# A change to a kernel

A Trainium2 kernel in raw Bass. Each change is traced through the code before it is run; then its result is given, and at the end why.

## The inputs

From the reference program:

~~~python
kernel_name = 'mk_perceiver_d4_seqx_r8_7ef273'
~~~

The reference program's inputs, by name, type and shape:

~~~text
x: float32 [64, 32, 128]
ctx_1024: float32 [64, 257, 128]
L0_xattn_W1: float32 [128, 128]
L0_xattn_b1: float32 [128]
L0_xattn_W2: float32 [128, 128]
L0_xattn_b2: float32 [128]
L0_xattn_gamma: float32 [128]
L0_xattn_beta: float32 [128]
L0_attn_A_log: float32 [128, 16]
L0_attn_D_param: float32 [128]
L0_attn_W_delta: float32 [128, 128]
L0_attn_b_delta: float32 [128]
L0_attn_W_B: float32 [128, 16]
L0_attn_W_C: float32 [128, 16]
L0_attn_W_router: float32 [128, 4]
L0_attn_Wg: float32 [4, 128, 256]
L0_attn_Wu: float32 [4, 128, 256]
L0_attn_Wd: float32 [4, 256, 128]
L0_attn_wn_exp: float32 [4, 256]
L0_attn_norm_w: float32 [128]
L0_ffn_router_w: float32 [128, 4]
L0_ffn_router_b: float32 [4]
L0_ffn_wq: float32 [4, 128, 128]
L0_ffn_bq: float32 [4, 128]
L0_ffn_wk: float32 [4, 128, 128]
L0_ffn_bk: float32 [4, 128]
L0_ffn_wv: float32 [4, 128, 128]
L0_ffn_bv: float32 [4, 128]
L0_ffn_wo: float32 [4, 128, 128]
L0_ffn_bo: float32 [4, 128]
L1_xattn_edge_index: int32 [2, 16]
L1_xattn_Wq: float32 [128, 128]
L1_xattn_bq: float32 [128]
L1_xattn_Wk: float32 [128, 128]
L1_xattn_bk: float32 [128]
L1_xattn_Wv: float32 [128, 128]
L1_xattn_bv: float32 [128]
L1_attn_w_q: float32 [128, 128]
L1_attn_w_k: float32 [128, 128]
L1_attn_w_v: float32 [128, 128]
L1_attn_w_o: float32 [128, 128]
L1_ffn_w12: float32 [8, 256, 128]
L1_ffn_w3: float32 [8, 128, 128]
L1_ffn_shared_w1: float32 [512, 128]
L1_ffn_shared_w2: float32 [512, 128]
L1_ffn_shared_w3: float32 [128, 512]
L1_ffn_router_w: float32 [8, 128]
L1_ffn_expert_bias: float32 [8]
L2_xattn_hW: float32 [128, 128]
L2_xattn_hb: float32 [128]
L2_xattn_cW: float32 [128, 128]
L2_xattn_cb: float32 [128]
L2_xattn_qW: float32 [128, 128]
L2_xattn_qb: float32 [128]
L2_xattn_kW: float32 [128, 128]
L2_xattn_kb: float32 [128]
L2_xattn_vW: float32 [128, 128]
L2_xattn_vb: float32 [128]
L2_xattn_oW: float32 [128, 128]
L2_xattn_ob: float32 [128]
L2_attn_wq: float32 [128, 128]
L2_attn_bq: float32 [128]
L2_attn_wk: float32 [128, 128]
L2_attn_bk: float32 [128]
L2_attn_wv: float32 [128, 128]
L2_attn_bv: float32 [128]
L2_attn_wo: float32 [128, 128]
L2_attn_bo: float32 [128]
L2_ffn_gate_w: float32 [16, 128]
L2_ffn_w1: float32 [16, 128, 512]
L2_ffn_w2: float32 [16, 512, 128]
L3_xattn_ln1_g: float32 [128]
L3_xattn_ln1_b: float32 [128]
L3_xattn_ln2_g: float32 [128]
L3_xattn_ln2_b: float32 [128]
L3_xattn_Wq: float32 [128, 1024]
L3_xattn_Wkv: float32 [128, 2048]
L3_xattn_Wo: float32 [1024, 128]
L3_attn_w_qkvw: float32 [128, 512]
L3_attn_w_out: float32 [128, 128]
L3_ffn_ln1_g: float32 [128]
L3_ffn_ln1_b: float32 [128]
L3_ffn_ln2_g: float32 [128]
L3_ffn_ln2_b: float32 [128]
L3_ffn_Wq: float32 [128, 128]
L3_ffn_Wk: float32 [128, 128]
L3_ffn_Wv: float32 [128, 128]
L3_ffn_Wo: float32 [128, 128]
L3_ffn_Wg: float32 [128, 8]
L3_ffn_W1: float32 [8, 128, 512]
L3_ffn_b1: float32 [8, 512]
L3_ffn_W2: float32 [8, 512, 128]
L3_ffn_b2: float32 [8, 128]
~~~

## The kernel

This version passes the check below. Parts that the changes do not touch are left out, as marked.

~~~python
from contextlib import ExitStack
import numpy as np
import concourse.bass as bass
from concourse import mybir
F32 = mybir.dt.float32
BF16 = mybir.dt.bfloat16
I32 = mybir.dt.int32
ALU = mybir.AluOpType
ACT = mybir.ActivationFunctionType
AXX = mybir.AxisListType.X
P = 128
NB, S, D = 64, 32, 128
NTOK = NB * S
NT = NTOK // P
BT = P // S
# ... lines 16 to 19 left out
H, HD = 16, 8
HG = 4
NG = H // HG
# ... lines 23 to 56 left out
    layer, _, work = name.partition("_")
# ... lines 58 to 61 left out
        self.tally, self.engine, self.count, self.seen, self.n = tally, engine, {}, {}, 0
    def done(self, name, key, by=1):
        t, sem = self.tally, f"{self.engine}_{work_of(name)}"
        self.count[sem] = self.count.get(sem, 0) + by
        assert not t.dry or (name, key) not in t.at, (name, key)
        t.at[name, key] = sem, self.count[sem]
        return t.sem(sem), by
    def step(self):
        self.n += 1
        return self.done(f"{self.engine}_step", self.n)
    def prev(self):
        return f"{self.engine}_step", self.n
    def due(self, *events):
        out = {}
        for event in events:
            if event is None:
                continue
            name, key = event
            if any(isinstance(k, int) and k < 0 for k in (key if isinstance(key, tuple) else (key,))):
                continue
            sem, value = ("any", 1) if self.tally.dry else self.tally.at[event]
            if value > max(self.seen.get(sem, 0), out.get(sem, 0)):
                out[sem] = value
        if self.tally.dry:
            return []
        self.seen.update(out)
        return [(self.tally.sem(sem), value) for sem, value in out.items()]
# ... lines 89 to 91 left out
    def take(self, *shape, parts=P):
        n = int(np.prod(shape))
        lo = self.at
        self.at += n
        assert self.at <= self.hi, ("region full", self.at, self.hi)
        ap = self.arena[0:parts, lo:lo + n]
        if len(shape) == 2:
            ap = ap.rearrange("p (a b) -> p a b", a=shape[0])
        if len(shape) == 3:
            ap = ap.rearrange("p (a b c) -> p a b c", a=shape[0], b=shape[1])
        return ap
# ... lines 103 to 126 left out
    return sum(w for _, w in pack)
# ... lines 128 to 133 left out
def spread(ap, shape, *axes):
    for ax in axes:
        ap = ap.unsqueeze(ax)
    return ap.broadcast_to(shape)
# ... lines 138 to 149 left out
        self.PS = stack.enter_context(nc.psum_tensor("PS", [P, 8, 512], F32))
# ... lines 151 to 155 left out
        self.C = columns(CONST_PACK, self.const_words)
# ... lines 157 to 175 left out
def norm_stats_dve(e, T, tag, q, src, eps, small, ready=None, twice=False, by_act=False, key=None):
# ... lines 177 to 197 left out
    e.reciprocal(s1, s0).then_inc(*T.step())
# ... lines 199 to 204 left out
def norm_apply_dve(e, T, tag, q, dst, src, small, gamma=None, beta=None, twice=False, key=None):
# ... lines 206 to 228 left out
def norm_dve(e, T, tag, dst, src, eps, small, ready=None, gamma=None, beta=None, twice=False):
# ... lines 230 to 241 left out
def norm_pool(e, T, g, tag, small, twice=False, qs=range(NQ)):
# ... lines 243 to 246 left out
    norm_pool(e, T, g, tag, small, qs=(q,))
# ... lines 248 to 266 left out
    for _ in range(n):
# ... lines 268 to 272 left out
def cols_pe(e, T, g, tag, src, free, banks, ready=None, warm=(0, 0, 0, 0), qs=range(NQ)):
# ... lines 274 to 283 left out
        free[b] = cols(tag, q)
# ... lines 285 to 291 left out
def cols_act(e, T, g, tag, dst, banks, by_position=False, qs=range(0, NQ, 2)):
    for q in qs:
# ... lines 294 to 296 left out
        e.copy(o, i).then_inc(*T.done("cols_act", (tag, q)))
def cols_dve(e, T, g, tag, dst, banks, by_position=False, qs=range(1, NQ, 2)):
# ... lines 299 to 303 left out
def lin_pe(e, T, g, tag, w_, src, free, banks, ready, qs=range(NQ)):
# ... lines 305 to 310 left out
        free[b] = lin(tag, q)
def lin_act(e, T, g, tag, dst, banks, bias=None, qs=range(0, NQ, 2)):
    n = dst.shape[0]
    for q in qs:
# ... lines 315 to 317 left out
        if bias is None:
            e.copy(o, i).then_inc(*T.done("lin_act", (tag, q)))
        else:
            e.activation(o, i, ACT.Identity, bias=bias).then_inc(*T.done("lin_act", (tag, q)))
def lin_dve(e, T, g, tag, dst, banks, bias=None, qs=range(1, NQ, 2)):
# ... lines 323 to 339 left out
    free[b] = after
# ... lines 341 to 347 left out
    free[b] = ("shift", tag)
# ... lines 349 to 352 left out
def soft_dve(e, T, tag, x, n, small):
# ... lines 354 to 363 left out
    e.reciprocal(small, small).then_inc(*T.step())
# ... lines 365 to 406 left out
def rows_to_x_dve(e, T, g, tag, b, q, bias=None, tmp=None):
# ... lines 408 to 428 left out
        norm_pool(e, T, self.g, self.n, self.g.small, qs=(q,))
    def start_dve(self, e, T, by_position=False):
# ... lines 431 to 437 left out
    def start_pe(self, e, T, free, fill=None):
# ... lines 439 to 443 left out
        cols_pe(e, T, g, self.n, g.XN, free, range(4), warm=warm, qs=range(NQ - 1))
        if fill is not None:
            fill()
        cols_pe(e, T, g, self.n, g.XN, free, range(4), warm=warm, qs=(NQ - 1,))
    def start_act(self, e, T, by_position=False):
# ... lines 449 to 458 left out
class CrossAttention:
# ... lines 460 to 465 left out
    def __init__(self, g, tag, room, qT, scale, O, slots, shift=None, unread=0, turned=False):
# ... lines 467 to 472 left out
        self.pT = [room.take(2 * P) for _ in range(2)]
# ... lines 474 to 500 left out
    def pe(self, e, T, free, ready, more, steps, idle, first=None):
        g, tag, PS = self.g, self.tag, self.g.PS
# ... lines 503 to 566 left out
    def act(self, e, T, more, steps, first=None):
        g, tag, PS = self.g, self.tag, self.g.PS
# ... lines 569 to 574 left out
        def keys_out(i):
            for w in T.due(("x_key_turn", (tag, i)), ("x_scores", (tag, i - 3))):
                e.wait_ge(*w)
            e.copy(self.kT[i % 3], PS[:, self.TURN_BANK, :]).then_inc(*T.done("x_kT_act", (tag, i)))
# ... lines 579 to 584 left out
        for i in range(steps):
# ... lines 586 to 589 left out
            if i < NT:
                for w in T.due(("x_turned", (tag, i)), ("x_sum", (tag, i - 2))):
                    e.wait_ge(*w)
                e.copy(self.pT[i % 2], PS[:, 3, 0:2 * P]).then_inc(*T.done("x_pT", (tag, i)))
# ... lines 594 to 599 left out
    def dve(self, e, T, more, steps):
        tag, PS = self.tag, self.g.PS
# ... lines 602 to 617 left out
        def output(i):
# ... lines 619 to 621 left out
            e.reciprocal(st[:, 3:4], st[:, 2:3]).then_inc(*T.step())
# ... lines 623 to 644 left out
        room = g.room(0)
# ... lines 646 to 661 left out
        g, W, free = self.g, self.g.W, dict.fromkeys(range(8))
# ... lines 663 to 690 left out
        cols_act(e, T, g, 0, g.XT, self.COLS, qs=(0,))
# ... lines 692 to 774 left out
class L0Attn(Layer):
# ... lines 776 to 781 left out
        room = g.room(1)
# ... lines 783 to 785 left out
        self.rest = [room.take(QW) for _ in range(2)]
# ... lines 787 to 819 left out
        g, PS, SN, E, F = self.g, self.g.PS, self.SN, self.E, self.F
        W, free = g.W, dict.fromkeys(range(8))
# ... lines 822 to 912 left out
    def act(self, e, T):
        g, PS, SN, E = self.g, self.g.PS, self.SN, self.E
# ... lines 915 to 919 left out
        def prepare(q, k):
            c, r = cut(q), self.rest[q % 2]
            if k == 0:
                for w in T.due(("a0_bc", q)):
                    e.wait_ge(*w)
                e.copy(parts[0:96, c], PS[0:96, self.MB, :]).then_inc(*T.done("a0_high", q))
            if k == 2:
                for w in T.due(("a0_rest", q)):
                    e.wait_ge(*w)
                e.copy(parts[32:64, c], r[32:64]).then_inc(*T.step())
                e.copy(parts[64:96, c], r[64:96]).then_inc(*T.done("a0_middle", q))
# ... lines 931 to 934 left out
            if k == 4:
# ... lines 936 to 940 left out
                e.copy(parts[64:96, c], r[64:96]).then_inc(*T.done("a0_parts", q))
# ... lines 942 to 956 left out
        for i in range(self.STEPS):
# ... lines 958 to 969 left out
            if q is not None:
                for w in T.due(("a0_yturned", q)):
                    e.wait_ge(*w)
                e.copy(quarter(self.acc, q), four(PS[:, self.DB, :])).then_inc(*T.done("a0_acc", q))
# ... lines 974 to 1039 left out
    def dve(self, e, T):
        g, PS, SN, E, F = self.g, self.g.PS, self.SN, self.E, self.F
# ... lines 1042 to 1045 left out
        def prepare(q, k):
            c, r = cut(q), self.rest[q % 2]
# ... lines 1048 to 1074 left out
        def route(q, part):
# ... lines 1076 to 1091 left out
            e.reciprocal(soft, soft).then_inc(*T.step())
# ... lines 1093 to 1121 left out
            e.reciprocal(soft, soft).then_inc(*T.step())
# ... lines 1123 to 1128 left out
        for i in range(self.STEPS):
# ... lines 1130 to 1177 left out
            if n is not None:
                q, x = self.place(n)
                rows = slice(4 * q, 4 * q + 4)
# ... lines 1181 to 1202 left out
class HeadAttention:
    def __init__(self, g, tag, room, qT, kT, ready, xT, wv, scale, OT, *, key_mask=None, block=None, softcap=None,
                 bias_col=None, bias_row=None, repeated=None, keepall=False):
        self.g, self.tag, self.qT, self.kT, self.ready, self.xT = g, tag, qT, kT, ready, xT
        self.wv, self.scale, self.OT, self.key_mask, self.block = wv, scale, OT, key_mask, block
        self.softcap, self.bias_col, self.bias_row, self.repeated = softcap, bias_col, bias_row, repeated
        self.keepall = keepall
        self.kB = [room.take(BT * HG * S) for _ in range(3)]
        if repeated is None:
            self.xR = [room.take(BT * HG * S) for _ in range(3)]
        self.pr = [room.take(H, S) for _ in range(NT if keepall else 3)]
        self.pT = [room.take(NG * P) for _ in range(2)]
        self.vB = [room.take(BT * D) for _ in range(3)]
        self.mx, self.sm = room.take(NT, H), room.take(NT, H)
        self.rest = room
    def output(self, q):
        return "h_out", (self.tag, 4 * q + 3)
    def score_bank(self, i):
        return NG * (i % 2) if self.keepall else 0
    def tile(self, i):
        return self.repeated[i] if self.repeated is not None else self.xR[i % 3]
    def pe_scores(self, e, T, free, i):
        g, PS, at0 = self.g, self.g.PS, self.score_bank(i)
        for w in T.due(*free_of(free, at0), ("h_keys", (self.tag, i)), *self.ready(i // 4)):
            e.wait_ge(*w)
        for n in range(NG):
            r = slice(S * n, S * n + S)
# ... lines 1230 to 1233 left out
        for n in range(NG if self.key_mask is not None else 0):
            k = e.matmul(PS[:, at0 + n, 0:P], self.block, spread(self.key_mask(i), [P, HG, S], 1), start=False, stop=True)
        k.then_inc(*T.done("h_scores", (self.tag, i)))
        free[at0] = ("h_less" if self.softcap is None else "h_tanh"), (self.tag, i)
        for n in range(1, NG):
            free[at0 + n] = free[at0]
    def pe_values(self, e, T, free, i):
        PS, b, x = self.g.PS, 4 + i % 2, self.tile(i)
# ... lines 1242 to 1246 left out
        free[b] = ("h_biased" if self.bias_row is not None else "h_masked"), (self.tag, i)
    def pe_turn(self, e, T, free, i):
        PS, p = self.g.PS, self.pr[i % len(self.pr)].rearrange("p (g h) k -> p g (h k)", g=NG)
        for w in T.due(free[6], ("h_normal", (self.tag, i))):
            e.wait_ge(*w)
        for n in range(NG):
            k = e.transpose(PS[:, 6, P * n:P * n + P], p[:, n, :], self.g.C["ident"])
        k.then_inc(*T.done("h_turned", (self.tag, i)))
        free[6] = ("h_pT", (self.tag, i))
    def pe_average(self, e, T, free, i):
        PS = self.g.PS
        for w in T.due(free[7], ("h_pT", (self.tag, i)), ("h_masked", (self.tag, i))):
            e.wait_ge(*w)
        for j in range(BT):
            for n in range(NG):
                k = e.matmul(PS[S * n:S * n + S, 7, S * j:S * j + S], self.vB[i % 3][:, D * j + S * n:D * j + S * n + S],
                             self.pT[i % 2][:, P * n + S * j:P * n + S * j + S], start=True, stop=True)
        k.then_inc(*T.done("h_average", (self.tag, i)))
        free[7] = ("h_out", (self.tag, i))
    def pe(self, e, T, free, fill=None):
# ... lines 1267 to 1276 left out
    def dve_less(self, e, T, i):
        g, tag, at0 = self.g, self.tag, self.score_bank(i)
        sc = g.PS[:, at0:at0 + NG, 0:P].rearrange("p g (h k) -> p g h k", h=HG)
        p = self.pr[i % len(self.pr)]
        if self.softcap is None:
            m4 = self.mx[:, i, :].rearrange("p (g h) -> p g h", g=NG)
# ... lines 1283 to 1287 left out
            e.tensor_tensor(p.rearrange("p (g h) k -> p g h k", g=NG), sc, spread(m4, [P, NG, HG, S], 3),
                            ALU.subtract).then_inc(*T.done("h_less", (tag, i)))
        else:
            for w in T.due(("h_tanh", (tag, i))):
                e.wait_ge(*w)
            e.scalar_tensor_tensor(out=p, in0=p, scalar=self.softcap, in1=spread(g.C["causal"], [P, H, S], 1),
# ... lines 1294 to 1299 left out
            e.tensor_tensor(p, p, spread(self.mx[:, i, :], [P, H, S], 2), ALU.subtract).then_inc(*T.done("h_less", (tag, i)))
    def dve_values(self, e, T, i):
        tag = self.tag
        v = self.vB[i % 3].rearrange("p (g h d) -> p g h d", h=HG, d=HD)
        own = spread(spread(self.g.C["rowmask"], [P, BT * NG, HG], 1), [P, BT * NG, HG, HD], 3)
# ... lines 1305 to 1307 left out
        if self.bias_row is None:
            e.tensor_tensor(v, src.rearrange("p (g h d) -> p g h d", h=HG, d=HD), own,
                            ALU.mult).then_inc(*T.done("h_masked", (tag, i)))
        else:
            e.tensor_tensor(four(self.vB[i % 3]), four(src), spread(self.bias_row, [P, BT, D], 1),
# ... lines 1313 to 1316 left out
    def dve(self, e, T, fill=None):
        tag = self.tag
        for i in range(NT + 2):
            if 0 <= i - 1 < NT:
# ... lines 1321 to 1326 left out
                e.reciprocal(sm, sm).then_inc(*T.done("h_total", (tag, i - 1)))
# ... lines 1328 to 1332 left out
    def act_repeat(self, e, T, i):
        d4 = self.tile(i).rearrange("p (b h k) -> p b h k", b=BT, h=HG)
# ... lines 1335 to 1338 left out
        e.copy(d4, spread(x3, [P, BT, HG, S], 2)).then_inc(
            *T.done("h_repeated", (self.tag if self.repeated is None else "shared", i)))
    def act_exp(self, e, T, i):
        tag, p = self.tag, self.pr[i % len(self.pr)]
        if self.softcap is not None:
            sc = self.g.PS[:, 0:NG, 0:P].rearrange("p g (h k) -> p g h k", h=HG)
            for n in range(NG):
                for w in T.due(("h_scores", (tag, i)), ("h_turned", (tag, i - 3))):
                    e.wait_ge(*w)
                k = e.activation(p.rearrange("p (g h) k -> p g h k", g=NG)[:, n], sc[:, n], ACT.Tanh,
                                 scale=self.scale / self.softcap)
# ... lines 1350 to 1352 left out
        if self.softcap is None:
# ... lines 1354 to 1356 left out
    def act_turned(self, e, T, i):
        for w in T.due(("h_turned", (self.tag, i)), ("h_average", (self.tag, i - 2))):
            e.wait_ge(*w)
        e.copy(self.pT[i % 2], self.g.PS[:, 6, :]).then_inc(*T.done("h_pT", (self.tag, i)))
    def act_out(self, e, T, i):
        o, ps = self.OT[:, P * i:P * i + P], self.g.PS[:, 7, 0:P]
        for w in T.due(("h_average", (self.tag, i))):
            e.wait_ge(*w)
        if self.bias_col is None:
            e.copy(o, ps).then_inc(*T.done("h_out", (self.tag, i)))
        else:
            e.activation(o, ps, ACT.Identity, bias=self.bias_col).then_inc(*T.done("h_out", (self.tag, i)))
    def act(self, e, T, fill=None):
# ... lines 1370 to 1383 left out
    def pool_keys(self, e, T, i):
        src = self.kT[:, P * i:P * i + P].rearrange("p (b k) -> p b k", b=BT)
        dst = self.kB[i % 3].rearrange("p (b h k) -> p b h k", b=BT, h=HG)
        for w in T.due(*self.ready(i // 4), ("h_scores", (self.tag, i - 3))):
            e.wait_ge(*w)
        for b in range(BT):
            k = e.tensor_tensor(dst[:, b], spread(src[:, b, :], [P, HG, S], 1), spread(self.g.C["headmask"], [P, HG, S], 2),
                                ALU.mult)
        k.then_inc(*T.done("h_keys", (self.tag, i)))
    def pool_normal(self, e, T, i, ready):
        p = self.pr[i % len(self.pr)]
        for w in T.due(ready):
            e.wait_ge(*w)
        e.tensor_tensor(p, p, spread(self.sm[:, i, :], [P, H, S], 2), ALU.mult).then_inc(*T.done("h_normal", (self.tag, i)))
    def pool_start(self, e, T):
        self.pool_keys(e, T, 0)
        self.pool_keys(e, T, 1)
    def pool(self, e, T):
        for i in range(NT + 2):
            if 0 <= i - 1 < NT:
                self.pool_normal(e, T, i - 1, ("h_total", (self.tag, i - 1)))
# ... lines 1405 to 1411 stand in the diff
        self.N = len(parts) * NT
# ... lines 1413 to 1421 stand in the diff
        return "h_out", (self.tag, NT * x + 4 * q + 3)
    def done(self, m):
        x, i = divmod(m - 6, NT)
        return (x, i // 4) if i % 4 == 0 and 0 <= x < len(self.parts) else None
    def pe(self, e, T, free, more):
        g, tag, PS = self.g, self.tag, self.g.PS
        def scores(m):
            (qT, kT, ready, keys, wv, mask), i = self.part(m)
            for w in T.due(*free_of(free, 0), ("h_keys", (tag, m)), *ready(i // 4)):
                e.wait_ge(*w)
            for n in range(NG):
                r = slice(S * n, S * n + S)
# ... lines 1434 to 1437 left out
            for n in range(NG if mask is not None else 0):
                k = e.matmul(PS[:, n, 0:P], self.block, spread(mask(i), [P, HG, S], 1), start=False, stop=True)
            k.then_inc(*T.done("h_scores", (tag, m)))
            for n in range(NG):
                free[n] = ("h_less" if self.softcap is None else "h_tanh"), (tag, m)
        def values(m):
            wv, i = self.parts[m // NT][4].rearrange("p (n h d) -> p h n d", n=NG, h=HG), m % NT
            for w in T.due(free[4]):
                e.wait_ge(*w)
            for j in range(BT):
                for h in range(HG):
                    k = e.matmul(PS[S * h:S * h + S, 4, S * j:S * j + S].rearrange("p (n d) -> p n d", n=NG),
                                 self.xT[:, P * i + S * j:P * i + S * j + S], wv[:, h], start=True, stop=True)
            k.then_inc(*T.done("h_values", (tag, m)))
            free[4] = ("h_masked", (tag, m))
        def turn(m):
            p = self.pr[m % 3].rearrange("p (g h) k -> p g (h k)", g=NG)
            for w in T.due(free[6], ("h_exp", (tag, m))):
                e.wait_ge(*w)
            for n in range(NG):
                k = e.transpose(PS[:, 6, P * n:P * n + P], p[:, n, :], g.C["ident"])
# ... lines 1459 to 1479 stand in the diff
            if m >= self.N:
                idle_pe(e, T, g, free, 0, 1)
            more(m)
            if 0 <= m - 2 < self.N:
                average(m - 2)
    def dve(self, e, T, more):
        g, tag, PS = self.g, self.tag, self.g.PS
        def less(m):
            sc = PS[:, 0:NG, 0:P].rearrange("p g (h k) -> p g h k", h=HG)
            m4 = self.mx[m % 3].rearrange("p (g h) -> p g h", g=NG)
            for w in T.due(("h_scores", (tag, m))):
                e.wait_ge(*w)
            e.tensor_reduce(m4, sc, AXX, ALU.max).then_inc(*T.step())
            for w in T.due(T.prev(), ("h_turned", (tag, m - 3))):
                e.wait_ge(*w)
# ... lines 1495 to 1507 stand in the diff
                e.wait_ge(*w)
            e.tensor_tensor(self.pT[m % 2].rearrange("p (a q) -> p a q", q=S), PS[:, 6, :].rearrange("p (a q) -> p a q", q=S),
                            spread(g.C["causal"], wide, 1), ALU.mult).then_inc(*T.done("h_pT", (tag, m)))
        for m in range(self.N + 3):
            if m < self.N and self.softcap is None:
                less(m)
            if 0 <= m - 1 < self.N and self.softcap is not None:
                turned(m - 1)
            if 0 <= m - 2 < self.N:
                divide(m - 2)
            more(m)
# ... lines 1519 to 1532 stand in the diff
                    for w in T.due(("h_scores", (tag, m)), ("h_turned", (tag, m - 3))):
                        e.wait_ge(*w)
# ... lines 1535 to 1544 stand in the diff
                e.copy(self.pT[(m - 1) % 2], PS[:, 6, :]).then_inc(*T.done("h_pT", (tag, m - 1)))
            more(m)
    def pool(self, e, T, more, first=None, then=None):
        tag = self.tag
        def keys(m):
            (qT, kT, queries, ready, wv, mask), i = self.part(m)
            src = kT[:, P * i:P * i + P].rearrange("p (b k) -> p b k", b=BT)
            dst = self.kB[m % 3].rearrange("p (b h k) -> p b h k", b=BT, h=HG)
            for w in T.due(*ready(i // 4), ("h_scores", (tag, m - 3))):
                e.wait_ge(*w)
            for b in range(BT):
                k = e.tensor_tensor(dst[:, b], spread(src[:, b, :], [P, HG, S], 1), spread(self.g.C["headmask"], [P, HG, S], 2),
# ... lines 1557 to 1563 stand in the diff
        keys(0)
        keys(1)
        if then is not None:
            then()
        for m in range(self.N + 3):
            if m + 2 < self.N:
                keys(m + 2)
            more(m)
class L0Ffn(Layer):
    n, E, unread = 2, 4, 8
    def __init__(self, g):
        self.g = g
        E, W = self.E, g.W
        room = g.room(2)
        self.qT, self.OT = [g.XN.rearrange("p t d -> p (t d)"), room.take(NTOK)], room.take(NTOK)
# ... lines 1579 to 1586 left out
        self.heads = HeadStream(g, "f0", late, [
            (self.qT[x % 2], self.kT[x % 2], lambda q, x=x: [self.made(0, x, q), ("f0_mask", x)],
             lambda q, x=x: [self.made(1, x, q)], W["f0_wv"][:, self.of(x)], lambda i, x=x: self.diag[x][:, i, :]) for x in range(E)], g.XT, 0.5, self.OT, self.block)
        self.room = Region(g.arena, room.at, room.hi)
    def of(self, x):
        return slice(D * x, D * x + D)
# ... lines 1593 to 1604 left out
    def pe(self, e, T):
        g, W, E, free = self.g, self.g.W, self.E, dict.fromkeys(range(8))
# ... lines 1607 to 1611 left out
        def project(x, k, q, banks):
            name, dst, w_, b_ = self.projection(k, x)
            lin_pe(e, T, g, (name, x), w_, g.XT, free, banks, lambda q: [cols(2, q)], qs=(q,))
# ... lines 1615 to 1618 left out
        b = self.heads.BANK
# ... lines 1620 to 1624 left out
        free[b] = ("f0_bias", 0)
        def more(m):
# ... lines 1627 to 1629 left out
            if self.heads.done(m) is not None:
                x, q = self.heads.done(m)
                rows_pe(e, T, g, ("f0_o", x), self.OT, W["f0_wo"][:, self.of(x)], q, b, free, [self.heads.output(x, q)],
                        ("f0_biased", 4 * x + q))
        self.heads.pe(e, T, free, more)
    def act(self, e, T):
        g = self.g
        self.start_act(e, T)
        def project(x, k, q, banks):
            name, dst, w_, b_ = self.projection(k, x)
# ... lines 1640 to 1644 left out
        def more(m):
            if self.piece(m) is not None:
                project(*self.piece(m), (self.heads.BANK,))
# ... lines 1648 to 1666 left out
    def dve(self, e, T):
# ... lines 1668 to 1675 left out
        def project(x, k, q, banks):
            name, dst, w_, b_ = self.projection(k, x)
# ... lines 1678 to 1695 left out
        def more(m):
            if m == 0:
                for w in T.due(("f0_bias_out", 0)):
                    e.wait_ge(*w)
                e.tensor_tensor(self.bias, four(g.PS[:, self.heads.BANK, :]), W["f0_bo"].rearrange("p (x d) -> p x d", x=E),
# ... lines 1701 to 1703 left out
            if self.piece(m) is not None:
                project(*self.piece(m), (self.heads.BANK,))
            if self.heads.done(m) is not None:
# ... lines 1707 to 1710 left out
                e.tensor_tensor(self.tmp[o % 2], four(g.PS[:, self.heads.BANK, :]), spread(self.bias[:, x, :], [P, 4, D], 1),
# ... lines 1712 to 1730 left out
        room = g.room(3)
# ... lines 1732 to 1739 left out
        g, W, free = self.g, self.g.W, dict.fromkeys(range(8))
# ... lines 1741 to 1794 left out
        room = g.room(6)
# ... lines 1796 to 1804 left out
        g, W, free = self.g, self.g.W, dict.fromkeys(range(8))
# ... lines 1806 to 1814 left out
        free[7] = ("x2_kc", 0)
# ... lines 1816 to 1911 left out
        PS, b, hT, x = self.g.PS, self.bank(n), self.hT[n % 2], self.places[n][0]
# ... lines 1913 to 1919 left out
        free[b] = ("e_weighed", (self.tag, n))
# ... lines 1921 to 1935 left out
class L1Attn(Layer):
    n = 4
    KINDS = ("k", "q")
    def __init__(self, g):
        self.g = g
        room = g.room(4)
        self.dst = [room.take(NTOK), room.take(NTOK)]
        self.rows, self.ms = [room.take(NT, D) for _ in range(2)], [room.take(NT, H) for _ in range(2)]
        self.squares = [room.take(4 * H, HD) for _ in range(2)]
        self.OT = room.take(NTOK)
        self.heads = HeadStream(g, 4, room, [(self.dst[1], self.dst[0], lambda q: [cols("a1_q", q)], lambda q: [cols("a1_k", q)],
                                              g.W["a1_wvT"], None)], g.XT, float(1.0 / np.sqrt(np.float32(HD))), self.OT,
                                softcap=50.0)
# ... lines 1949 to 1958 left out
    def pe(self, e, T):
        g, W, free = self.g, self.g.W, dict.fromkeys(range(8))
# ... lines 1961 to 1968 left out
        def more(m):
            b = self.heads.BANK
# ... lines 1971 to 1976 left out
    def act(self, e, T):
        g = self.g
        self.start_act(e, T)
        for n in range(2 * NQ + 1):
            if n < 2 * NQ:
# ... lines 1982 to 1987 left out
                e.copy(quarter(self.rows[n % 2], q), four(ps)).then_inc(*T.done("a1_rows", n))
            if n:
# ... lines 1990 to 1992 left out
                e.activation(mq, mq, ACT.Sqrt, scale=1.0 / HD, bias=g.C["eps_root"]).then_inc(*T.done("a1_sqrt", n - 1))
# ... lines 1994 to 1999 left out
    def pool(self, e, T):
        def normal(pieces):
            for n in pieces:
# ... lines 2003 to 2005 left out
                e.tensor_tensor(r, r, spread(self.mean_squares(n), [P, 4 * H, HD], 2), ALU.mult).then_inc(*T.done("a1_normal", n))
# ... lines 2007 to 2011 left out
    def dve(self, e, T):
        g = self.g
        self.start_dve(e, T)
        for n in range(2 * NQ + 1):
# ... lines 2016 to 2020 left out
            if n:
# ... lines 2022 to 2024 left out
                e.reciprocal(mq, mq).then_inc(*T.done("a1_root", n - 1))
# ... lines 2026 to 2037 left out
class L1Ffn(Layer):
# ... lines 2039 to 2042 left out
        room = g.room(5)
        self.sc, self.sel, self.work = room.take(NT, E), room.take(NT, E), room.take(NT, E)
        self.room = Region(g.arena, room.at, room.hi)
# ... lines 2046 to 2061 left out
    def pe(self, e, T):
        g, W, free = self.g, self.g.W, dict.fromkeys(range(8))
# ... lines 2064 to 2069 left out
        before = None
        for part, n, at in self.order:
            x, q = part.places[n]
            for f in range(part.n_hidden):
                k = at + f
                b = 2 * (k % 3)
                for b, w_, name, after in zip((b, b + 1), self.weights(x, f), ("f1_gate", "f1_up"), ("f1_silu", "f1_hidden")):
                    for w in T.due(free[b], cols(5, q)):
                        e.wait_ge(*w)
                    e.matmul(g.PS[:, b, :], w_, g.XT[:, cut(q)], start=True, stop=True).then_inc(*T.done(name, k))
# ... lines 2080 to 2087 left out
    def act(self, e, T):
        g = self.g
        self.start_act(e, T)
        for q in (0, 2):
            for w in T.due(("rows_out", ("f1_r", q))):
                e.wait_ge(*w)
            e.copy(quarter(self.sc, q), four(g.PS[:, 4 + q, 0:4 * self.E])).then_inc(*T.done("f1_logit_act", q))
# ... lines 2095 to 2113 left out
    def dve(self, e, T):
# ... lines 2115 to 2125 left out
        e.reciprocal(sc, sc).then_inc(*T.step())
# ... lines 2127 to 2135 left out
        before = None
# ... lines 2137 to 2155 left out
class L2Attn(Layer):
# ... lines 2157 to 2161 left out
        room = g.room(7)
        self.qT, self.kT, self.OT = room.take(NTOK), room.take(NTOK), room.take(NTOK)
# ... lines 2164 to 2170 left out
        g, W, h, free = self.g, self.g.W, self.heads, dict.fromkeys(range(8))
# ... lines 2172 to 2178 left out
        for b, src, ready, name, after in ((0, h.mx.rearrange("p t h -> p (t h)"), ("h_less", (7, NT - 1)), "a2_best_turned", "a2_best"),
                                           (1, self.sel.rearrange("p a s -> p (a s)"), ("a2_sel", 0), "a2_sel_turned", "a2_chosen")):
# ... lines 2181 to 2218 left out
    def dve(self, e, T):
# ... lines 2220 to 2236 left out
        e.reciprocal(h.sm, h.sm).then_inc(*T.done("a2_sel", 0))
# ... lines 2238 to 2245 left out
class L2Ffn(Layer):
# ... lines 2247 to 2254 left out
        room = g.room(8)
        room.hi -= L3Cross.EARLY
        self.back, self.slot, self.gate = room.take(NT, D), room.take(NT).bitcast(I32), room.take(NT)
# ... lines 2258 to 2262 left out
        self.room = Region(g.arena, room.at, room.hi)
# ... lines 2264 to 2266 left out
        self.before = [room.take(NT, E), room.take(NT, E)]
# ... lines 2268 to 2301 left out
        g, W, E, CAP, HC, free = self.g, self.g.W, self.E, self.CAP, self.HC, dict.fromkeys(range(8))
# ... lines 2303 to 2310 left out
        free[0] = ("f2_place", 0)
# ... lines 2312 to 2341 left out
        self.after.free = free
    def act(self, e, T):
        g, E = self.g, self.E
        self.start_act(e, T)
        for q in (0, 2):
            for w in T.due(("rows_out", ("f2_r", q))):
                e.wait_ge(*w)
            e.copy(quarter(self.probs, q), four(g.PS[:, 4 + q, 0:4 * E])).then_inc(*T.done("f2_logit_act", q))
        soft_act(e, T, 8, self.probs)
        self.after.act_products(e, T)
        for a in (0, 2, 4):
            for w in T.due(("f2_turned", a)):
                e.wait_ge(*w)
            e.copy(self.sT[:, 512 * a:512 * a + 512], g.PS[:, 1 + a, :]).then_inc(*T.done("f2_sT_act", a))
# ... lines 2356 to 2361 left out
    def pool(self, e, T):
        g, t = self.g, self.g.t
        self.start_pool(e, T)
        e.memset(self.back, 0.0).then_inc(*T.done("f2_cleared", 0))
# ... lines 2366 to 2405 left out
        before, other = self.before
# ... lines 2407 to 2461 left out
class L3Cross(Layer):
# ... lines 2463 to 2468 left out
        room = Region(g.arena, g.MID_LO, g.MID_HI)
# ... lines 2470 to 2476 left out
        room = Region(g.arena, ARENA - self.EARLY, ARENA)
# ... lines 2478 to 2480 left out
        room = Region(g.arena, g.MID_HI + self.SKIP, ARENA - self.EARLY)
# ... lines 2482 to 2484 left out
        self.pT = [room.take(2, NH * S) for _ in range(3)]
# ... lines 2486 to 2564 left out
        W, PS = self.g.W, self.g.PS
# ... lines 2566 to 2575 left out
    def act_products(self, e, T):
        for n in range(8):
# ... lines 2578 to 2582 left out
            else:
                e.copy(o, ps).then_inc(*T.done("x3_folded", n))
# ... lines 2585 to 2645 left out
    def key_var_early(self, e, T, i):
        mean, var, less = self.key_mean(e, T, i)
        e.tensor_scalar(less, mean, -1.0, None, ALU.mult).then_inc(*T.step())
        e.tensor_scalar(var, var, 1e-5, None, ALU.add).then_inc(*T.done("k3_var", i))
    def key_var(self, e, T, i):
        mean, var, less = self.key_mean(e, T, i)
        e.tensor_tensor(less, self.own("minus").broadcast_to([P, BT * 2]), mean, ALU.mult).then_inc(*T.step())
# ... lines 2653 to 2669 left out
    def pe(self, e, T):
        g, W, PS, NH, NS, UL, free = self.g, self.g.W, self.g.PS, self.NH, self.NS, self.UL, self.free
        for w in T.due(free[6], ("x3_last", 0)):
            e.wait_ge(*w)
        e.transpose(PS[:, 6, 0:NB], self.last, g.C["ident"][0:NB, 0:NB]).then_inc(*T.done("x3_last_turned", 0))
        free[6] = ("x3_lastT", 0)
# ... lines 2676 to 2775 left out
    def act(self, e, T):
        g, PS, NS, UL = self.g, self.g.PS, self.NS, self.UL
# ... lines 2778 to 2785 left out
        def queries(i, k, b):
# ... lines 2787 to 2789 left out
            e.copy(o, ps).then_inc(*T.done("k3_query_act", (i, k)))
# ... lines 2791 to 2812 left out
        for n in range(NB + BT - 1):
# ... lines 2814 to 2816 left out
            if n < NB:
                for w in T.due(("k3_wturned", (n, 0)), ("k3_chunks", n - 3)):
                    e.wait_ge(*w)
                e.copy(self.pT[n % 3][:, 0, :], PS[:, 4, :]).then_inc(*T.done("k3_pT_act", n))
            if n + 1 < NB:
                exps(n + 1, (2, 3))
            if n >= 3 and n % 2 and n - 2 < NB:
                for m in (n - 3, n - 2):
# ... lines 2825 to 2827 left out
                    e.copy(o, ps).then_inc(*T.done("k3_oT_act", m))
# ... lines 2829 to 2832 left out
            if n < NB and n % 2:
# ... lines 2834 to 2836 left out
                e.copy(self.p3[m % 2], PS[:, 4, :]).then_inc(*T.done("k3_p3", m))
# ... lines 2838 to 2868 left out
    def dve(self, e, T):
        g, W, PS, NS, UL, UP = self.g, self.g.W, self.g.PS, self.NS, self.UL, self.UP
# ... lines 2871 to 2908 left out
        def normal(n):
            st = self.st[:, n % 2]
            for k in (0, 2):
# ... lines 2912 to 2914 left out
                e.reciprocal(over, st[:, 4 + k:6 + k]).then_inc(*T.step())
# ... lines 2916 to 2925 left out
        for n in range(NB + BT - 1):
            i, j = divmod(n, BT)
            if n < NB:
# ... lines 2929 to 2933 left out
                e.tensor_copy(self.pT[n % 3][:, 1, :], PS[:, 5, :]).then_inc(*T.done("k3_pT_dve", n))
# ... lines 2935 to 2955 left out
class L3Attn(Layer):
# ... lines 2957 to 2960 left out
    PASSES_AT = {0: (("first", 0), ("second", 0)), 1: (("sums", 0), ("first", 1)), 2: (("second", 1), ("sums", 1)),
# ... lines 2962 to 2969 left out
    def __init__(self, g):
        self.g = g
        NP, NU = self.NP, self.NU
# ... lines 2973 to 2982 left out
        room = Region(g.arena, g.MID_LO, L3Cross.last_words(g))
        self.pa, self.pb = [[room.take(self.JE, n2)] for _ in range(2)]
        self.pa.append(room.take(self.JE, n2))
        room = Region(g.arena, g.MID_HI + L3Cross.SKIP, g.spare.lo)
# ... lines 2987 to 2990 left out
        room = Region(g.arena, ARENA - L3Cross.EARLY, ARENA - L3Ffn.EARLY)
# ... lines 2992 to 3028 left out
    def rest(self, table):
# ... lines 3030 to 3059 left out
    def turn_pe(self, e, T, free, t, b):
# ... lines 3061 to 3063 left out
        e.transpose(g.PS[:, b, 0:P], g.XN[:, t % 2, :], g.C["ident"]).then_inc(*T.done("m3_xturned", t))
        free[b] = ("m3_xT", t)
    def features_pe(self, e, T, free, q, k, b):
        g, w_ = self.g, self.g.W["a3_w"]
# ... lines 3068 to 3082 left out
    def pe(self, e, T):
# ... lines 3084 to 3107 left out
        def subtract(u):
            w_ = 2 * NP
# ... lines 3110 to 3142 left out
    def turned_act(self, e, T, t, b):
# ... lines 3144 to 3148 left out
        e.copy(o, self.g.PS[:, b, 0:P].rearrange("p (b h r) -> p b h r", b=nb, r=2)).then_inc(*T.done("m3_xT", t))
    def features_act(self, e, T, q, k, b):
        for w in T.due(("m3_z_out", (q, k)), ("m3_mixed", self.NU * (q - 2) + self.NU - 1)):
            e.wait_ge(*w)
        e.copy(self.z[q % 2][:, 4 * k:4 * k + 4, :], four(self.g.PS[:, b, :])).then_inc(*T.done("m3_z_act", (q, k)))
# ... lines 3154 to 3165 left out
    def act(self, e, T):
        g, PS = self.g, self.g.PS
        fence_before(e, T, self.n)
        def turned_back(q, b):
            for w in T.due(("m3_back_turned", q)):
                e.wait_ge(*w)
            e.copy(self.yT[q], PS[:, b, :]).then_inc(*T.done("m3_yT", q))
# ... lines 3173 to 3234 left out
    def pool(self, e, T):
        fence_before(e, T, self.n)
        features = [("m3_z_act", (self.LAST, 2)), ("m3_z_dve", (self.LAST, 3))]
        rest = [(what, self.unit(u)) for several in self.rest(self.PASSES_AT) for what, u in several]
# ... lines 3239 to 3281 left out
    def mix_dve(self, e, T, U, sums):
# ... lines 3283 to 3285 left out
        e.reciprocal(total, total).then_inc(*T.step())
# ... lines 3287 to 3308 left out
    def dve(self, e, T):
# ... lines 3310 to 3326 left out
        def weigh(u):
# ... lines 3328 to 3333 left out
            e.reciprocal(total, total).then_inc(*T.step())
# ... lines 3335 to 3385 left out
class L3Ffn(Layer):
# ... lines 3387 to 3489 left out
    def pe(self, e, T):
# ... lines 3491 to 3542 left out
        def turn(k):
# ... lines 3544 to 3546 left out
            e.transpose(g.PS[:, b, 0:P], self.x[k % self.SLOTS][:, 0:D], C["ident"]).then_inc(*T.done("f3_turned", k))
# ... lines 3548 to 3573 left out
    def act(self, e, T):
# ... lines 3575 to 3579 left out
        def turned(q):
# ... lines 3581 to 3583 left out
            e.copy(quarter(self.rows[1], q)[:, :, 0:D], quarter(self.rows[0], q)[:, :, 0:D]).then_inc(*T.done("f3_parts", q))
# ... lines 3585 to 3594 left out
        for q in range(NQ):
            for w in T.due(("f3_gates_turned", q)):
                e.wait_ge(*w)
            e.copy(self.wT[:, cut(q)], g.PS[0:self.E, 4 + q, :]).then_inc(*T.done("f3_wT", q))
# ... lines 3599 to 3648 left out
    def pick(self, e, T, q):
# ... lines 3650 to 3678 left out
        e.tensor_tensor(quarter(self.both, q), quarter(self.sel[0], q), quarter(self.sel[1], q), ALU.add).then_inc(*T.step())
        for j in range(4 * q, 4 * q + 4):
            for w in T.due(T.prev()):
                e.wait_ge(*w)
            e.tensor_tensor(self.run[:, j + 1, :], self.run[:, j, :], self.both[:, j, :], ALU.add).then_inc(*T.step())
# ... lines 3684 to 3686 left out
    def spot(self, e, T, q):
# ... lines 3688 to 3708 left out
        e.reciprocal(g1, self.den).then_inc(*T.step())
# ... lines 3710 to 3748 left out
    def dve(self, e, T):
# ... lines 3750 to 3764 left out
        def more(m):
            if self.heads.done(m) is not None:
# ... lines 3767 to 3770 left out
                e.tensor_tensor(x, four(g.PS[:, self.heads.BANK, :]), x, ALU.add).then_inc(*T.done("f3_second", q))
# ... lines 3772 to 3809 left out
        for q in range(NQ):
            x = quarter(g.X, q)
            for c in range(self.K):
                for w in T.due((f"f3_back{q}", (q, 1)), T.prev()):
                    e.wait_ge(*w)
                e.tensor_tensor(x, x, quarter(self.back[c], q), ALU.add).then_inc(*(T.done("f3_final", q) if c else T.step()))
# ... lines 3816 to 4001 left out
~~~

## The check

Each version is built for the chip and then run in the instruction-level simulator with its race detector on. The run must end, and the outputs must be finite and agree with the reference within bounds. A version can fail by a data race, a semaphore race, a deadlock, NaN or inf, wrong values, a read of memory that it has not written, or a refusal by the build. The simulator fills memory that was never written with NaN and refuses most reads of bytes that still belong to an earlier tile.

## Change 1, to the kernel above

~~~diff
--- before.py
+++ after.py
@@ -1405,7 +1405,7 @@
             if i + 2 < NT:
                 self.pool_keys(e, T, i + 2)
 class HeadStream:
-    BANK = 5
+    BANK, WIDE = 5, S + HG
     def __init__(self, g, tag, room, parts, xT, scale, OT, block=None, softcap=None):
         self.g, self.tag, self.parts, self.xT, self.scale, self.OT, self.block = g, tag, parts, xT, scale, OT, block
         self.softcap = softcap
@@ -1413,9 +1413,10 @@
         self.kB = [room.take(BT * HG * S) for _ in range(3)]
         self.pr = [room.take(H, S) for _ in range(3)]
         self.pT = [room.take(NG * P) for _ in range(2)]
-        self.vB = [room.take(BT * D) for _ in range(3)]
+        self.vB = [room.take(BT * NG * self.WIDE) for _ in range(3)]
         self.mx = [room.take(H) for _ in range(3)]
-        self.rest = [room.take(P) for _ in range(2)]
+        self.rest = [room.take(H) for _ in range(2)]
+        self.mean = [room.take(P) for _ in range(2)]
     def part(self, m):
         return self.parts[m // NT], m % NT
     def output(self, x, q):
@@ -1459,21 +1460,26 @@
             k.then_inc(*T.done("h_turned", (tag, m)))
             free[6] = ("h_pT", (tag, m))
         def average(m):
-            v, p = self.vB[m % 3], self.pT[m % 2]
+            v, p, w_ = self.vB[m % 3], self.pT[m % 2], self.WIDE
             for w in T.due(free[7], ("h_pT", (tag, m)), ("h_masked", (tag, m)), ("h_cleared", tag)):
                 e.wait_ge(*w)
             for j in range(BT):
                 for n in range(NG):
-                    r = slice(S * n, S * n + S)
-                    k = e.matmul(PS[r, 7, S * j:S * j + S], v[:, D * j + S * n:D * j + S * n + S],
-                                 p[:, P * n + S * j:P * n + S * j + S], start=True, stop=True)
-            for n in range(NG):
-                k = e.matmul(PS[S * n:S * n + S, 7, P:2 * P], g.C["headsum"], p[:, P * n:P * n + P], start=True, stop=True)
+                    a = NG * j + n
+                    k = e.matmul(PS[S * j:S * j + S, 7, w_ * n:w_ * n + w_], p[:, P * n + S * j:P * n + S * j + S],
+                                 v[:, w_ * a:w_ * a + w_], start=True, stop=True)
             k.then_inc(*T.done("h_average", (tag, m)))
             free[7] = ("h_out", (tag, m))
+        def back(m):
+            for w in T.due(("h_mean", (tag, m))):
+                e.wait_ge(*w)
+            e.transpose(PS[:, 7, 2 * P:3 * P], self.mean[m % 2], g.C["ident"]).then_inc(*T.done("h_back", (tag, m)))
         for m in range(self.N + 3):
             if m < self.N:
                 scores(m)
+            if 0 <= m - 3 < self.N:
+                back(m - 3)
+            if m < self.N:
                 values(m)
             if 0 <= m - 1 < self.N:
                 turn(m - 1)
@@ -1495,13 +1501,16 @@
             e.tensor_tensor(self.pr[m % 3].rearrange("p (g h) k -> p g h k", g=NG), sc, spread(m4, [P, NG, HG, S], 3),
                             ALU.subtract).then_inc(*T.done("h_less", (tag, m)))
         def divide(m):
-            rest, i = self.rest[m % 2], m % NT
+            rest, both = self.rest[m % 2], PS[:, 7, 0:NG * self.WIDE].rearrange("p (n w) -> p n w", n=NG)
             for w in T.due(("h_average", (tag, m))):
                 e.wait_ge(*w)
-            e.reciprocal(rest, PS[:, 7, P:2 * P]).then_inc(*T.step())
-            for w in T.due(T.prev()):
-                e.wait_ge(*w)
-            e.tensor_tensor(self.OT[:, P * i:P * i + P], PS[:, 7, 0:P], rest, ALU.mult).then_inc(*T.done("h_out", (tag, m)))
+            e.reciprocal(rest.rearrange("p (n h) -> p n h", n=NG), both[:, :, S:]).then_inc(*T.step())
+            for w in T.due(T.prev(), ("h_back", (tag, m - 2))):
+                e.wait_ge(*w)
+            e.tensor_tensor(self.mean[m % 2].rearrange("p (n h d) -> p n h d", n=NG, h=HG),
+                            both[:, :, 0:S].rearrange("p n (h d) -> p n h d", h=HG),
+                            spread(rest.rearrange("p (n h) -> p n h", n=NG), [P, NG, HG, HD], 3),
+                            ALU.mult).then_inc(*T.done("h_mean", (tag, m)))
         def turned(m):
             wide = [P, NG * BT, S]
             for w in T.due(("h_turned", (tag, m)), ("h_average", (tag, m - 2))):
@@ -1519,14 +1528,21 @@
     def act(self, e, T, more):
         tag, PS = self.tag, self.g.PS
         def values(m):
-            v = self.vB[m % 3].rearrange("p (a h d) -> p a h d", h=HG, d=HD)
+            v = self.vB[m % 3].rearrange("p (a w) -> p a w", w=self.WIDE)[:, :, 0:S].rearrange("p a (h d) -> p a h d", h=HG)
             for w in T.due(("h_values", (tag, m)), ("h_average", (tag, m - 3)), ("h_cleared", tag)):
                 e.wait_ge(*w)
             for h in range(HG):
                 r = slice(S * h, S * h + S)
                 k = e.copy(v[r, :, h, :], PS[r, 4, 0:P].rearrange("p (a d) -> p a d", d=HD))
             k.then_inc(*T.done("h_masked", (tag, m)))
+        def out(m):
+            i = m % NT
+            for w in T.due(("h_back", (tag, m))):
+                e.wait_ge(*w)
+            e.copy(self.OT[:, P * i:P * i + P], PS[:, 7, 2 * P:3 * P]).then_inc(*T.done("h_out", (tag, m)))
         for m in range(self.N + 3):
+            if m >= 3 and self.softcap is None:
+                out(m - 3)
             if m < self.N:
                 p, scale, before = self.pr[m % 3], self.scale, "h_less"
                 if self.softcap is not None:
@@ -1535,10 +1551,14 @@
                     e.activation(p.rearrange("p (g h) k -> p g (h k)", g=NG), PS[:, 0:NG, 0:P], ACT.Tanh,
                                  scale=self.scale / self.softcap).then_inc(*T.done("h_tanh", (tag, m)))
                     scale, before = self.softcap, "h_tanh"
+                    if m >= 3:
+                        out(m - 3)
                 values(m)
                 for w in T.due((before, (tag, m))):
                     e.wait_ge(*w)
                 e.activation(p, p, ACT.Exp, scale=scale).then_inc(*T.done("h_exp", (tag, m)))
+            elif self.softcap is not None:
+                out(m - 3)
             if 0 <= m - 1 < self.N and self.softcap is None:
                 for w in T.due(("h_turned", (tag, m - 1)), ("h_average", (tag, m - 3))):
                     e.wait_ge(*w)
@@ -1557,7 +1577,9 @@
                                     ALU.mult)
             k.then_inc(*T.done("h_keys", (tag, m)))
         for v in self.vB:
-            k = e.memset(v, 0.0)
+            v = v.rearrange("p (a w) -> p a w", w=self.WIDE)
+            e.memset(v[:, :, 0:S], 0.0)
+            k = e.tensor_copy(v[:, :, S:], spread(self.g.C["rowmask"], [P, BT * NG, HG], 1))
         k.then_inc(*T.done("h_cleared", tag))
         if first is not None:
             first()
~~~

### Trace

1. The diff, hunk by hunk.
- Hunk 1: `WIDE = S + HG` = 36.
- Hunk 2: `vB` grows from 512 to 16·36 = 576 words per slot. `rest` shrinks to 16 words. New `mean`, two slots of 128 words.
- Hunk 3 (PE): `average` swaps operands and writes `PS[32j:32j+32, 7, 36n:36n+36]`; the `headsum` matmuls go. New `back(m)` transposes `mean[m % 2]` into `PS[:, 7, 256:384]`, event `h_back`, issued after `scores(m)`.
- Hunk 4 (DVE): `divide` reads bank 7 columns 0:144, writes `rest` and `mean`, signals `h_mean` instead of `h_out`.
- Hunk 5 (ACT): `values` writes the first 32 of each 36 columns; new `out(m)` copies bank 7 columns 256:384 to `OT`, signals `h_out`.
- Hunk 6: `out(m - 3)` placed in the softcap branches.
- Hunk 7 (Pool): memset of `vB[:, :, 0:32]`, copy of `rowmask` into columns 32:36.

2. Arithmetic. `pT` has partitions (h, k) and columns (n, j, q). The stationary slice `p[:, 128n + 32j : +32]` gives 32 output partitions, starting at 32j, which is 0, 32, 64 or 96. The moving slice is `v[:, 36a : 36a + 36]` with a = 4j + n, the same order (j, n) in which PE `values` fills bank 4. Columns 0:32 hold head h's values only on partitions 32h..32h+31, zero elsewhere. Columns 32:36 hold `rowmask`, used in `dve_values` as a [P, HG] head selector, so they yield each head's sum. `divide` spreads `rest` over d and writes `mean` as [token, (n h d)]. The transpose gives [feature, token], the layout of `OT`. The values agree with the old form.

3. Flags and operands. Every `average` matmul has `start=True, stop=True` on its own columns, so nothing accumulates and the cleared bits do no harm. The largest column is 144, clear of 256:384. `divide`'s multiply takes one PSUM input and one SBUF input. The Pool operands are SBUF only. The memset and the copy cover disjoint columns, and both precede `h_cleared` on the same partitions.

4. `mean` slots. `back(m)` waits `h_mean m`; `divide(m)` rewrites `mean[m % 2]` only after `("h_back", (tag, m - 2))`. `rest[m % 2]` is read by the multiply after `T.prev()`. Its rewrite two trips later follows `h_average m+2`, which follows `h_out m+1`, `h_back m+1` and `h_mean m+1`. Both slots are covered.

5. Bank 7, trip by trip. PE trip m issues scores(m), back(m-3), values(m), turn(m-1), more, average(m-2).
- Trip 2: average(0) writes columns 0:144, `free[7]` = `h_out 0`. DVE divide(0) waits `h_average 0` and reads.
- Trip 3: back(0) waits `h_mean 0`, so DVE has finished reading before PE writes 256:384. ACT out(0) waits `h_back 0` and reads. average(1) waits `free[7]` = `h_out 0`.
- Trip 10: back(7) after `h_mean 7`; out(7); average(8) after `h_out 7`; divide(8) after `h_average 8`.
- Last trip N+2: back(N-1), out(N-1); no average.

Could back(m) overwrite columns that out(m-1) still reads? `h_mean m` follows `h_average m`, which waited `h_out m-1`. The Trainium skill, "PSUM — Partial Sum Buffer", forbids two engines on one bank and quadrant at once, even on disjoint columns; here the chain average, divide, back, out, average is strictly serial.

6. First use of bank 7. `back` has no `free[7]` wait, but back(0) follows `h_mean 0`, hence average(0), which takes the inherited `free[7]`. After the stream `free[7]` = `h_out N-1`, now the true last access of the bank.

7. Event counts on ACT. Without softcap, `out(m - 3)` runs for m = 3..N+2, once each for 0..N-1. With softcap, m = 3..N-1 goes through the inner `if m >= 3`, and m = N..N+2 through the `elif`; N = 16 in L1Attn, so indices 0..12 and 13..15, no repeat. `h_out` keeps its name, so consumers find it through `T.at`. `work_of` is left out, so the semaphore chosen for `h_back` and `h_mean` is not visible.

8. Deadlock, no softcap. ACT trip m: out(m-3), values(m), exp(m), pT copy(m-1), more. DVE trip m: less(m), divide(m-2), more.
- back(m-3) needs divide(m-3), DVE trip m-1, which needs average(m-3) from PE trip m-1 and `h_back m-5` from PE trip m-2.
- out(m-3) needs back(m-3), early in PE trip m.
- PE values(m) needs `h_masked m-1`, ACT trip m-1. turn(m-1) needs `h_exp m-1` and `h_pT m-2`, both ACT trip m-1.
- average(m-2) needs `h_out m-3` (start of ACT trip m), `h_pT m-2` and `h_masked m-2`.
- `more(m)` on PE projects into bank 5 and waits on the previous evacuation, from an earlier trip of ACT or DVE.

Every wait points to an earlier place in these orders; no cycle forms.

9. Deadlock, softcap. ACT trip m: tanh(m), out(m-3), values(m), exp(m). tanh(m) needs scores(m) and `h_turned m-3`. scores(m) needs `h_tanh m-1`. DVE trip m runs turned(m-1), needing PE turn(m-1) of trip m and `h_average m-3`, then divide(m-2), needing the end of PE trip m. back(m-3) needs DVE trip m-1, which needs only PE trip m-1. In the tail, `idle_pe` on bank 0 waits `h_tanh N-1`. All of these can be met.

10. Consumers of `OT`. `done(m)` fires at m - 6 = 16x + 4q and waits `h_out` 16x + 4q + 3 = m - 3. out(m-3) opens ACT trip m (with softcap it comes after tanh(m)) and needs back(m-3), issued before `more(m)` in the same PE trip. The last case in L0Ffn: N = 64, x = 3, q = 3, m = 66 = N + 2, waiting on out(63), issued in ACT trip 66. One trip later a placement of `back` would have deadlocked; this one precedes `more`.

11. Rewrite of `OT` by the next expert, now from ACT. rows_pe of (0, 0) reads tiles 0..3 in PE trip 6. out(16) rewrites tile 0 after `h_back 16`, from PE trip 19. The Trainium skill, "TensorE: Matmul & The Clock Gate", states that matmuls complete in program order, so that read is finished. For q = 3 the read is in trip 18 and out(28) follows trip 31.

12. `vB` and `pT`. ACT values(m) still waits `h_average m-3` and `h_cleared`; `average` still waits `h_pT`, `h_masked`, `h_cleared`. `pT[m % 2]` is rewritten after `h_average m-2`, and it is now read as the stationary operand of those same matmuls.

13. Space. Growth per stream: 3·64 + 2·128 − 2·112 = 224 words, 896 bytes per partition. The room bounds and the L3Ffn stream's setup are left out, so the total cannot be formed.

14. Weighing. No fault appears in the printed lines. The riskiest new access is PE's transpose into bank 7 beside DVE's and ACT's reads; `("h_mean", (tag, m))` in `back` and `free[7]` in `average` close it. The remaining exposure is the "region full" assert and the unseen semaphore naming. The version is expected to pass.

Verdict before the run: it passes the check (chance of passing: 80 in 100).

### Result

The version passed the check.

## Why change 1 passed

A near version failed with a data race:

~~~text
PsumBankConflict: PSUM bank conflict (core 0): PE WRITE(PS) and the earlier Activation READ(PS) both use PSUM bank 7, partitions 0-31, and nothing orders them: the earlier instruction is Activation instruction #378 and engine PE is only synchronized with Activation instructions through #377.
Prior Instruction I-21730 : ACT TensorCopy wait:S[s_pe_back]>=1 out=[dt.float32@arena_set+23249:[[53200, 128], [1, 128]]] in=[dt.float32@PS_set+3840:[[4096, 128], [1, 128]]]  update:S[s_act_out]++1
[cut]
~~~

From that version to this one:

~~~diff
--- before.py
+++ after.py
@@ -1470,7 +1470,7 @@
                                  v[:, w_ * a:w_ * a + w_], start=True, stop=True)
             k.then_inc(*T.done("h_average", (tag, m)))
-            free[7] = ("h_mean", (tag, m))
+            free[7] = ("h_out", (tag, m))
         def back(m):
-            for w in T.due(("h_mean", (tag, m)), ("h_out", (tag, m - 1))):
+            for w in T.due(("h_mean", (tag, m))):
                 e.wait_ge(*w)
             e.transpose(PS[:, 7, 2 * P:3 * P], self.mean[m % 2], g.C["ident"]).then_inc(*T.done("h_back", (tag, m)))
~~~

The place most exposed is PSUM bank 7, now shared by three engines. `average` writes columns 0:144 (4·36), DVE's `divide` reads them, `back` transposes into 256:384, and ACT's `out` reads those. The deciding rule is in the Trainium skill, "PSUM — Partial Sum Buffer": two engines on one bank and quadrant must be ordered even at disjoint columns, or the chip raises a collision error and a colliding read can return wrong data.

The line that holds is `free[7] = ("h_out", (tag, m))`: average(m+1) waits until ACT has read tile m, so average, divide, back and out run in series.

The near version had `free[7] = ("h_mean", (tag, m))`, which orders average(m+1) after DVE only. The message names ACT's copy from `PS_set+3840` = 7·512 + 256 under `S[s_pe_back]>=1`, which is out(0). The PE write is cut from the message; of the stream's printed PE writes to bank 7, the first one left unordered with out(0) is average(1), whose first matmul covers partitions 0-31 in the same trip. Its `("h_out", (tag, m - 1))` sat in `back`, so back(1) waited for out(0) one trip after average(1). That wait is not needed in this version: `h_mean m` follows `h_average m`, which waited on `h_out m-1`. The pass comes from the simulator; no chip run is shown.

The trace in hindsight. Step 5 decided it: it ran the chain average, divide, back, out, average and quoted `free[7]` = `h_out 0` as what average(1) waits on, the very wait the near version lacked. Step 2 took the contents of `rowmask` from its use in `dve_values`, step 7 left semaphore naming to the unprinted `work_of`, step 8's bank 5 waits and step 9's `idle_pe` wait sit in left-out lines, and step 13 could not form the space total. The pass settles these: the "region full" assert did not fire, and in the simulator no semaphore race or deadlock arose, and the values agreed.

To carry over. When a change adds a reader on another engine to a PSUM bank, even at disjoint columns, check that the event gating PE's next write to that bank is the last reader's completion, and find which PE write comes next in trip order.
